# A change to a kernel

A Trainium2 kernel in raw Bass. Each change is traced through the code before it is run; then its result is given, and at the end why.

## The inputs

From the reference program:

~~~python
kernel_name = 'mk_audio_tower_d2_tok_audfeat512_r4_4d01a3'
~~~

The reference program's inputs, by name, type and shape:

~~~text
x: float32 [16, 750, 128]
L0_tok_kernel: float32 [3, 128, 384]
L0_attn_q_w: float32 [128, 128]
L0_attn_kv_w: float32 [256, 128]
L0_ffn_Wg: float32 [128, 8]
L0_ffn_W1: float32 [8, 128, 256]
L0_ffn_b1: float32 [8, 256]
L0_ffn_W2: float32 [8, 256, 128]
L0_ffn_b2: float32 [8, 128]
L1_attn_W_in: float32 [128, 512]
L1_attn_b_in: float32 [512]
L1_attn_Wq: float32 [64, 32]
L1_attn_Wk: float32 [64, 32]
L1_attn_Wv: float32 [64, 64]
L1_attn_W_out: float32 [512, 128]
L1_attn_b_out: float32 [128]
L1_ffn_gate_w: float32 [8, 128]
L1_ffn_gate_b: float32 [8]
L1_ffn_sw1: float32 [2, 512, 128]
L1_ffn_sb1: float32 [2, 512]
L1_ffn_sw2: float32 [2, 128, 512]
L1_ffn_sb2: float32 [2, 128]
L1_ffn_rw1: float32 [8, 512, 128]
L1_ffn_rb1: float32 [8, 512]
L1_ffn_rw2: float32 [8, 128, 512]
L1_ffn_rb2: float32 [8, 128]
~~~

## The kernel

This version passes the check below. Parts that the changes do not touch are left out, as marked.

~~~python
from contextlib import ExitStack
import concourse.bass as bass
from concourse import mybir
F32 = mybir.dt.float32
F32R = mybir.dt.float32r
ALU = mybir.AluOpType
ACT = mybir.ActivationFunctionType
AX = mybir.AxisListType
P = 128
B = 16
T_IN = 750
WINDOW = 3
T = T_IN - WINDOW + 1
HALF = T // 2
TILES = -(-T // P)
ROWS = [min(P, T - P * c) for c in range(TILES)]
LAST = ROWS[-1]
HALVES = [slice(0, HALF), slice(HALF, T)]
# ... lines 19 to 32 left out
def semaphores(nc, ctx, tag=""):
    made = []
    def clear():
        with nc.Block() as block:
            @block.sync
            def _(sp):
                for s in made:
                    sp.sem_clear(s)
        for s in made:
            nc.release_semaphore(s)
    def sem(name):
        made.append(nc.alloc_semaphore(f"{name}{tag}"))
        return made[-1]
    ctx.callback(clear)
# ... lines 47 to 58 left out
def normalize(pool, g, rows, b, centred, n):
    tiles = bass.ds(b * TILES, TILES)
# ... lines 61 to 65 left out
def take_statistics(dve, g, b, tiles):
    for c in tiles:
        at = bass.ds(b * TILES + c, 1)
# ... lines 69 to 79 left out
        sem = semaphores(nc, ctx, "_" + tag)
        def sb(name, shape):
            return ctx.enter_context(nc.sbuf_tensor(f"{name}_{tag}", shape, F32))
# ... lines 83 to 159 left out
def turn_tiles(pe, g, turn, rows):
    for c, n in enumerate(ROWS):
        last = pe.transpose(turn[:, c // 4, (c % 4) * P:(c % 4) * P + n], rows[0:n, c, :], g.ident[0:n, 0:n])
# ... lines 163 to 182 left out
def quasi_recurrent(nc, g, x, w):
    GATES = 3
    with ExitStack() as ctx:
        def sb(name, shape, dt=F32):
            return ctx.enter_context(nc.sbuf_tensor(name, shape, dt))
        sem = semaphores(nc, ctx)
# ... lines 189 to 209 left out
        with nc.Block() as block:
            @block.sync
            def _(sp):
                sp.dma_start(w_raw[:, :, :], w.rearrange("k d n -> d k n")).then_inc(w_loaded, 16)
                def load(b, slot):
                    if at_least(b, 2):
                        sp.wait_ge(x_turned, b - 1)
                    sp.dma_start(x_rows[:, slot, 0:full_in, :],
                                 x[bass.ds(b, 1), 0:full_in * P, :].rearrange("o (c p) d -> (o p) c d", p=P)
                                 ).then_inc(x_loaded[slot], 16)
                    sp.dma_start(x_rows[0:rows_in[-1], slot, full_in, :],
                                 x[bass.ds(b, 1), full_in * P:T_IN, :].rearrange("o p d -> (o p) d")
# ... lines 222 to 224 left out
            def _(pe):
# ... lines 226 to 234 left out
                def convolve(b, slot):
                    pe.wait_ge(x_split, b + 1)
                    for gate in range(GATES):
# ... lines 238 to 240 left out
                        for h, cols in enumerate(HALVES):
                            for k in range(WINDOW):
                                for j, (a, m) in enumerate([(w_hi, x_hi), (w_hi, x_lo), (w_lo, x_hi)]):
                                    last = pe.matmul(out[:, h, 0:HALF], a[:, k, gate * P:(gate + 1) * P],
# ... lines 245 to 247 left out
                def turn_back(b, slot):
# ... lines 249 to 251 left out
                    for c, n in enumerate(ROWS):
# ... lines 253 to 266 left out
            def _(act):
# ... lines 268 to 275 left out
                def open_gates(b, slot):
                    for gate, func in enumerate([ACT.Tanh, ACT.Sigmoid, ACT.Sigmoid]):
# ... lines 278 to 280 left out
                        act.activation(gates[:, slot, gate, :].rearrange("p (h n) -> p h n", h=2),
                                       conv[gate % 2][:, :, 0:HALF], func).then_inc(gate_done, 1)
                def keep(b, slot):
                    act.wait_ge(h_turned, b + 1)
                    act.copy(g.h[:, bass.ds(b * TILES, 4), :], turn_out[:, 0, :].rearrange("p (c d) -> p c d", c=4))
                    act.copy(g.h[:, bass.ds(b * TILES + 4, 1), :], turn_out[:, 1:2, 0:P])
                    act.copy(g.h[0:LAST, bass.ds(b * TILES + 5, 1), :], turn_out[0:LAST, 1:2, P:2 * P]
# ... lines 288 to 335 left out
HEADS = 8
DH = P // HEADS
GROUPS = 2
GH = HEADS // GROUPS
UNITS = B * GROUPS
VCOLS = DH + 1
LANE = 32
def attention_inputs(nc, g, w, q_parts, k_parts, v_rows):
    SCALE = float(P) ** -0.5
    with ExitStack() as ctx:
        def sb(name, shape, dt=F32):
            return ctx.enter_context(nc.sbuf_tensor(name, shape, dt))
        sem = semaphores(nc, ctx)
# ... lines 349 to 359 left out
        v_out = sb("v_out", [P, 2, GROUPS, TILES, GH, VCOLS])
# ... lines 361 to 369 left out
        with nc.Block() as block:
# ... lines 371 to 379 left out
            def _(pe):
                def turn_rows(b, slot):
# ... lines 382 to 384 left out
                    for c, n in enumerate(ROWS):
# ... lines 386 to 388 left out
                def project(b, slot):
                    pe.wait_ge(split, b + 1)
                    for j in range(2):
                        if at_least(b, 1):
                            pe.wait_ge(lo_done[j], b)
                        for h, cols in enumerate(HALVES):
                            for k, (a, m) in enumerate([(w_hi, y_hi), (w_hi, y_lo), (w_lo, y_hi)]):
                                last = pe.matmul(proj[j][:, h, 0:HALF], a[:, j, :], m[:, slot, cols],
# ... lines 397 to 400 left out
                    for c, n in enumerate(ROWS):
# ... lines 402 to 407 left out
                        turn_rows(b + 1, 1 - slot)
                    project(b, slot)
                turn_rows(0, 0)
                steps(pe, B, 2, step)
            @block.scalar
            def _(act):
                def round_y(b, slot):
                    act.wait_ge(turned, b + 1)
                    if at_least(b, 2):
                        act.wait_ge(v_done, b - 1)
                    act.copy(y_hi[:, slot, 0:512], turn[:, 0, :])
                    act.copy(y_hi[:, slot, 512:T], turn[:, 1, 0:T - 512]).then_inc(rounded, 1)
                def keep(b, slot):
                    if at_least(b, 2):
                        act.wait_ge(stored[slot], (b - slot) * (8 * STORES))
                    for j in range(2):
                        act.wait_ge(done[j], b + 1)
                        act.mul(out_hi[j][:, slot, :].rearrange("p (h n) -> p h n", h=2), proj[j][:, :, 0:HALF],
                                SCALE if j == 0 else 1.0).then_inc(hi_done[j], 1)
                    act.wait_ge(v_done, b + 1)
                    if not at_least(b, 1):
                        act.wait_ge(ones_set, 1)
                    for c, n in enumerate(ROWS):
                        last = act.copy(v_out[0:n, slot, :, c, :, 0:DH],
                                        v_proj[0:n, c // 4, (c % 4) * P:(c % 4 + 1) * P]
                                        .rearrange("p (a k d) -> p a k d", a=GROUPS, k=GH))
                    last.then_inc(v_kept, 1)
                def step(b, slot):
                    if before(b, B - 1):
                        round_y(b + 1, 1 - slot)
                    keep(b, slot)
                round_y(0, 0)
                steps(act, B, 2, step)
            @block.vector
            def _(dve):
                def split_y(b, slot):
                    dve.wait_ge(rounded, b + 1)
                    dve.tensor_tensor(y_lo[:, slot, 0:512], turn[:, 0, :], y_hi[:, slot, 0:512].bitcast(F32),
                                      ALU.subtract)
                    dve.tensor_tensor(y_lo[:, slot, 512:T], turn[:, 1, 0:T - 512],
                                      y_hi[:, slot, 512:T].bitcast(F32), ALU.subtract).then_inc(split, 1)
                def low(b, slot):
                    for j in range(2):
                        dve.wait_ge(hi_done[j], b + 1)
                        dve.scalar_tensor_tensor(
                            out=out_lo[j][:, slot, :].rearrange("p (h n) -> p h n", h=2), in0=proj[j][:, :, 0:HALF],
                            scalar=SCALE if j == 0 else 1.0,
                            in1=out_hi[j][:, slot, :].bitcast(F32).rearrange("p (h n) -> p h n", h=2),
                            op0=ALU.mult, op1=ALU.subtract).then_inc(lo_done[j], 1)
                def step(b, slot):
                    if before(b, B - 1):
                        split_y(b + 1, 1 - slot)
                    low(b, slot)
                split_y(0, 0)
                steps(dve, B, 2, step)
            @block.sync
            def _(sp):
                def save(b, slot):
                    asker = (b + B // 2) % B
                    for j, (dram, batch) in enumerate([(q_parts, b), (k_parts, asker)]):
                        sp.wait_ge(lo_done[j], b + 1)
                        for part, src in enumerate([out_hi[j], out_lo[j]]):
                            sp.dma_start(dram[part, bass.ds(batch * P, P), :], src[:, slot, :].bitcast(F32)
                                         ).then_inc(stored[slot], 16)
                    sp.wait_ge(v_kept, b + 1)
                    sp.dma_start(v_rows[bass.ds(asker * GROUPS, GROUPS), :, :].rearrange("g p n -> p g n"),
                                 v_out[:, slot, :, :, :, :].rearrange("p g c k d -> p g (c k d)")
                                 ).then_inc(stored[slot], 16)
                steps(sp, B, 2, save)
                for slot in range(2):
                    sp.wait_ge(stored[slot], 16 * STORES * (B // 2))
def cross_attention(nc, g, w):
    with ExitStack() as ctx:
        q_parts = nc.dram_tensor("q_parts", (2, UNITS * GH * DH, T), F32, kind="Internal").ap()
        k_parts = nc.dram_tensor("k_parts", (2, UNITS * GH * DH, T), F32, kind="Internal").ap()
        v_rows = nc.dram_tensor("v_rows", (UNITS, P, TILES * GH * VCOLS), F32, kind="Internal").ap()
        attention_inputs(nc, g, w, q_parts, k_parts, v_rows)
        def sb(name, shape, dt=F32):
            return ctx.enter_context(nc.sbuf_tensor(name, shape, dt))
        sem = semaphores(nc, ctx)
# ... lines 488 to 494 stand in the diff
        TAIL = T - WIDE_KEYS
        RING = 3
        SHARE = 6
        PROBES = SHARE * STEPS
# ... lines 499 to 505 stand in the diff
        max_rows = sb("max_rows", [GH * TILES, P], F32R)
        ones = sb("ones", [1, PAIRS, T])
        o_cols = sb("o_cols", [P, T])
        o_raw = sb("o_raw", [P, TILES, GH, VCOLS])
        o_rows = sb("o_rows", [P, TILES, GH, DH])
        inverse = sb("inverse", [P, TILES, GH, 1])
        score = [ctx.enter_context(nc.psum_tensor(f"score{k}", [P, 2, 512], F32)) for k in range(2)]
# ... lines 513 to 525 stand in the diff
                for k in range(GH):
                    out.append(("exp", s, k))
                    if s == 4 and k == 1 and before(u, UNITS - 1):
                        out.append(("max", s, k))
                if s == 2 and at_least(u, 1):
                    out.append(("out", s, GH))
            return out
        PER_UNIT = len(tiles_of(1))
        first_tile = [1]
        for u in range(UNITS):
            first_tile.append(first_tile[-1] + len(tiles_of(u)))
        assert PER_UNIT % 2 == 0 and all(first_tile[u] == u * PER_UNIT for u in range(1, UNITS))
        OUT_LAST = first_tile[UNITS]
        def spot(u, kind, s=0, k=0):
            names = [t if t[0] == "exp" else t[:1] for t in tiles_of(u)]
            at = names.index(("exp", s, k) if kind == "exp" else (kind,))
            if isinstance(u, int):
                return first_tile[u] + at, (first_tile[u] + at) % 2
            return u * PER_UNIT + at, at % 2
        def probe_of(i):
            group, kind = divmod(i, 3)
            j, rest = divmod(group, 2 * (TILES // 2))
            return (j, *divmod(rest, 2), kind)
        def ring_at(u, s, k):
            return u * PROBES + ((STEPS + EARLY) * SHARE + s * SHARE + k)
        def probes_in(u, s):
            ahead, chunk = (1, s + EARLY) if s < STEPS - EARLY else (2, s - (STEPS - EARLY))
            if not before(u, UNITS - ahead):
                return []
            return [(ahead, chunk * SHARE + k, ring_at(u, s, k)) for k in range(SHARE)]
        opening = [(0, i, i) for i in range(PROBES)] + [(1, i, PROBES + i) for i in range(EARLY * SHARE)]
# ... lines 557 to 563 stand in the diff
                    pool.tensor_tensor(o_rows[:, :, :, :], o_raw[:, :, :, 0:DH],
                                       inverse[:, :, :, :].broadcast_to([P, TILES, GH, DH]), ALU.mult
                                       ).then_inc(divided, 1)
                    pool.wait_ge(divided, u + 1)
                    for c0, n, rows in [(0, TILES - 1, P), (TILES - 1, 1, LAST)]:
                        at = (u // GROUPS) * TILES + c0
                        h = g.h[0:rows, at:at + n, :].rearrange("p c (d k) -> p c k d", k=HEADS)[
                            :, :, (u % GROUPS) * GH:(u % GROUPS + 1) * GH, :]
                        last = pool.tensor_tensor(h, h, o_rows[0:rows, c0:c0 + n, :, :], ALU.add)
                    last.then_inc(added, 1)
            @block.sync
            def _(sp):
                def load_qk(u, slot):
                    if at_least(u, SLOTS):
                        sp.wait_ge(tile_filled, u * PER_UNIT - (SLOTS - 1) * PER_UNIT)
                    for stack, dram, parts in [(q_stack, q_parts, (0, 0, 1)), (k_stack, k_parts, (0, 1, 0))]:
                        for r, part in enumerate(parts):
                            heads = dram[part, bass.ds(u * (GH * DH), GH * DH), :].rearrange(
                                "(j k d) n -> k d j n", j=PAIRS, k=2)
                            for k in range(2):
                                at = k * LOWER + r * DH
                                sp.dma_start(stack[slot][at:at + DH, :, 0:T].bitcast(F32), heads[k, :, :, :]
                                             ).then_inc(qk_loaded[slot], 16)
# ... lines 587 to 594 stand in the diff
                        at = k * LOWER + MAX_ROW
                        sp.dma_start(q_stack[slot][at:at + 1, :, :].bitcast(F32).rearrange("o j (c p) -> o (j c) p", p=P),
                                     max_rows[k * PAIRS * TILES:(k + 1) * PAIRS * TILES, :].bitcast(F32)
                                     ).then_inc(row_loaded, 16)
                def step(u, slot):
                    if before(u, UNITS - 2):
                        load_qk(u + 2, (slot + 2) % SLOTS)
                        load_v(u + 2, (slot + 2) % SLOTS)
# ... lines 603 to 611 stand in the diff
                        sp.dma_start(k_stack[slot][at:at + 1, :, :].bitcast(F32), ones[:, :, :]
                                     ).then_inc(ones_placed, 16)
                place_row(0, 1)
                steps3(sp, UNITS, 2, 3, step)
            @block.tensor
            def _(pe):
                def await_qk(u, slot):
                    if isinstance(u, int):
                        pe.wait_ge(qk_loaded[slot], 16 * QK_LOADS * (u // SLOTS + 1))
                    else:
                        pe.wait_ge(qk_loaded[slot], (u // SLOTS) * (16 * QK_LOADS) + 16 * QK_LOADS)
                def probe(u, slot, item):
                    ahead, i, at = item
                    its_slot = (slot + ahead) % SLOTS
                    j, pair, k, kind = probe_of(i)
                    if i == 0:
                        await_qk(u + ahead, its_slot)
                    if at_least(at, RING):
                        pe.wait_ge(used, at - (RING - 1))
                    rows = slice(k * LOWER, k * LOWER + MAX_ROW)
                    for c, keys, at_col in ([(2 * pair, slice(WIDE_KEYS, T), 0), (2 * pair + 1, slice(WIDE_KEYS, T), TAIL)]
                                            if kind == 2 else [(2 * pair + kind, slice(0, WIDE_KEYS), 0)]):
                        last = pe.matmul(ring[i % RING][0:ROWS[c], at_col:at_col + keys.stop - keys.start],
                                         q_stack[its_slot][rows, j, c * P:c * P + ROWS[c]],
                                         k_stack[its_slot][rows, j, keys], start=True, stop=True)
                    last.then_inc(filled, 1)
                def claim(at):
                    if at_least(at, 2):
                        pe.wait_ge(tile_used, at - 1)
                def score_two(u, slot, s, item):
                    at, tile = spot(u, "exp", s, item)
                    m, j = divmod(item, PAIRS)
                    half, pair = divmod(s, TILES // 2)
                    c = 2 * pair + m
                    claim(at)
                    for k in range(2):
                        rows = slice(k * LOWER, k * LOWER + MAX_ROW + 1)
                        last = pe.matmul(score[tile][0:ROWS[c], k, 0:HALF], k_stack[slot][rows, j, c * P:c * P + ROWS[c]],
                                         q_stack[slot][rows, j, HALVES[half]], start=True, stop=True)
                    last.then_inc(tile_filled, 1)
                def turn_max(unit, at, tile):
                    pe.wait_ge(negated, unit + 1)
                    claim(at)
                    pe.transpose(score[tile][0:GH * TILES, 0, 0:P], neg_max[:, :], g.ident[:, :]).then_inc(tile_filled, 1)
                def turn_out(unit, at, tile):
                    pe.wait_ge(o_copied, unit * 2 + 2)
                    claim(at)
                    for c, n in enumerate(ROWS):
                        last = pe.transpose(score[tile][0:n, c // 4, (c % 4) * P:(c % 4 + 1) * P],
                                            o_cols[:, c * P:c * P + n], g.ident[:, :])
                    last.then_inc(tile_filled, 1)
                def sum_one(u, slot, s, m):
                    half, pair = divmod(s, TILES // 2)
                    c = 2 * pair + m
                    if s == 0 and m == 0:
                        pe.wait_ge(v_loaded[slot], 16 * (u // SLOTS + 1) if isinstance(u, int) else
                                   (u // SLOTS) * 16 + 16)
                    pe.wait_ge(tile_used, spot(u, "exp", s, (m + 1) * PAIRS - 1)[0] + 1)
# ... lines 670 to 677 stand in the diff
                def step(u, slot):
                    pe.wait_ge(row_loaded, u * (16 * ROW_LOADS) + 16 * ROW_LOADS)
                    if not at_least(u, 1):
                        pe.wait_ge(ones_placed, 16 * 2 * SLOTS)
                    for s in range(STEPS):
                        todo = probes_in(u, s)
                        def some(n):
                            for item in todo[:n]:
                                probe(u, slot, item)
                            del todo[:n]
                        def sums(m):
                            if s:
                                sum_one(u, slot, s - 1, m)
                            elif at_least(u, 1):
                                sum_one(u - 1, (slot + 2) % SLOTS, STEPS - 1, m)
                        score_two(u, slot, s, 0)
                        some(2)
                        score_two(u, slot, s, 1)
                        some(1)
                        sums(0)
                        if s == 4 and before(u, UNITS - 1):
                            turn_max(u + 1, *spot(u, "max"))
                        score_two(u, slot, s, 2)
                        some(2)
                        score_two(u, slot, s, 3)
                        some(1)
                        sums(1)
# ... lines 705 to 710 stand in the diff
                for item in opening[PROBES:]:
                    probe(0, 0, item)
                steps3(pe, UNITS, 2, 3, step)
                for m in range(2):
                    sum_one(UNITS - 1, (UNITS - 1) % SLOTS, STEPS - 1, m)
                turn_out(UNITS - 1, OUT_LAST, OUT_LAST % 2)
            @block.vector
            def _(dve):
                def take(u, item):
                    ahead, i, at = item
                    unit = u + ahead
                    j, pair, k, kind = probe_of(i)
                    if i == 0 and at_least(unit, 1):
                        dve.wait_ge(negated, unit)
                    dve.wait_ge(filled, at + 1)
                    if kind == 2:
                        dve.tensor_reduce(part_max[:, k, j, 2 * pair:2 * pair + 2, 1],
                                          ring[i % RING][:, 0:2 * TAIL].rearrange("p (c n) -> p c n", c=2),
                                          AX.X, ALU.max).then_inc(used, 1)
                    else:
                        c = 2 * pair + kind
                        dve.tensor_reduce(part_max[0:ROWS[c], k, j, c, 0:1], ring[i % RING][0:ROWS[c], :],
                                          AX.X, ALU.max).then_inc(used, 1)
                    if i == PROBES - 1:
                        dve.wait_ge(used, at + 1)
                        dve.tensor_reduce(neg_max[:, :], part_max[:, :, :, :, :].rearrange("p k j c h -> p (k j c) h"),
                                          AX.X, ALU.max, negate=True).then_inc(negated, 1)
                def invert(at):
                    dve.wait_ge(tile_used, at + 1)
                    dve.reciprocal(inverse[:, :, :, :], o_raw[:, :, :, DH:VCOLS]).then_inc(inverted, 1)
                def step(u, slot):
                    for s in range(STEPS):
                        if s == 4 and at_least(u, 1):
# ... lines 744 to 750 stand in the diff
                    take(0, item)
                steps3(dve, UNITS, 2, 3, step)
                invert(OUT_LAST)
            @block.scalar
            def _(act):
                def copy_o(u, half):
                    act.wait_ge(pv_done, u * STEPS + (half + 1) * (STEPS // 2))
                    act.copy(o_cols[:, HALVES[half]], o_sum[:, 0:HALF]).then_inc(o_copied, 1)
                def keep_out(unit, at, tile):
                    act.wait_ge(tile_filled, at + 1)
                    if at_least(unit, 1):
                        act.wait_ge(added, unit)
                    else:
                        act.wait_ge(padded, 1)
                    o = score[tile][:, :, :].rearrange("p b (c k e) -> p (b c) k e", k=GH, e=LANE)
                    act.copy(o_raw[:, 0:TILES - 1, :, :], o[:, 0:TILES - 1, :, 0:VCOLS])
                    act.copy(o_raw[0:LAST, TILES - 1:TILES, :, :], o[0:LAST, TILES - 1:TILES, :, 0:VCOLS]
                             ).then_inc(tile_used, 1)
                def keep_max(unit, at, tile):
                    act.wait_ge(tile_filled, at + 1)
                    if at_least(unit, 1):
                        act.wait_ge(row_loaded, unit * (16 * ROW_LOADS))
                    act.copy(max_rows[:, :], score[tile][0:GH * TILES, 0, 0:P]).then_inc(tile_used, 1)
                def step(u, slot):
                    for kind, s, k in tiles_of(u):
                        if kind == "max":
                            keep_max(u + 1, *spot(u, "max"))
                            continue
                        if kind == "out":
                            keep_out(u - 1, *spot(u, "out"))
                            continue
                        at, tile = spot(u, "exp", s, k)
                        m, j = divmod(k, PAIRS)
                        n = ROWS[2 * (s % (TILES // 2)) + m]
                        act.wait_ge(tile_filled, at + 1)
                        if at_least(u, 1) or s >= 2:
                            act.wait_ge(pv_done, u * STEPS + (s - 1))
                        act.activation(probs[0:n, s % 2, m, 2 * j:2 * j + 2, :], score[tile][0:n, :, 0:HALF], ACT.Exp
                                       ).then_inc(tile_used, 1)
                        if k == 0 and s == 1 and at_least(u, 1):
                            copy_o(u - 1, 1)
                        if k == 0 and s == 4:
                            copy_o(u, 0)
                keep_max(0, 0, 0)
                steps3(act, UNITS, 2, 3, step)
                copy_o(UNITS - 1, 1)
                keep_out(UNITS - 1, OUT_LAST, OUT_LAST % 2)
E_N = 8
AT = P - E_N
WIDE = AT + P
def router_logits(nc, g, wg_hi, wg_lo, bias, logits, tag, keep=None):
    with ExitStack() as ctx:
        def sb(name, shape, dt=F32):
            return ctx.enter_context(nc.sbuf_tensor(f"{name}_{tag}", shape, dt))
        def ps(name, shape):
            return ctx.enter_context(nc.psum_tensor(f"{name}_{tag}", shape, F32))
        sem = semaphores(nc, ctx, "_" + tag)
        rows = sb("r_rows", [P, 2, TILES, P]) if keep is None else None
        def rows_of(b):
            return rows[:, b % 2, :, :] if keep is None else keep[:, b * TILES:(b + 1) * TILES, 0:P]
        y_hi = sb("r_hi", [P, 2, T], F32R)
        y_lo = sb("r_lo", [P, 2, T], F32R)
        kept = sb("r_kept", [P, T])
        turn = [ps(f"r_turn{k}", [P, 2, 512]) for k in range(2)]
        sums = ps("r_sums", [P, 2, 512])
        back = ps("r_back", [P, 2, 4, P])
        OWN, SHIFTED = 2, 4
        centred, pool_ready, act_ready = sem("r_centred"), sem("r_pool_ready"), sem("r_act_ready")
        cleared, ready, turned, rounded, split, done, sums_kept, sums_turned = (
            sem("r_" + s) for s in ("cleared", "ready", "turned", "rounded", "split", "done", "sums_kept",
                                    "sums_turned"))
        with nc.Block() as block:
            @block.gpsimd
            def _(pool):
                for part in (wg_hi, wg_lo):
                    for around in (part[:, 0, 0:AT], part[:, 0, AT + E_N:WIDE]):
                        pool.memset(around.bitcast(F32), 0.0).then_inc(cleared, 1)
                pool.memset(logits[:, :, :, :], 0.0).then_inc(cleared, 1)
                for b in range(B):
                    if b >= 2 and keep is None:
# ... lines 831 to 839 left out
            def _(pe):
# ... lines 841 to 848 left out
                pe.wait_ge(cleared, 5)
                for b in range(B):
# ... lines 851 to 854 left out
                    for h, cols in enumerate(HALVES):
                        for i, (a, m) in enumerate([(wg_hi, y_hi), (wg_hi, y_lo), (wg_lo, y_hi)]):
                            last = pe.matmul(sums[:, h, 0:HALF], a[:, 0, cut], m[:, b % 2, cols],
# ... lines 858 to 860 left out
                for c, n in enumerate(ROWS):
# ... lines 862 to 883 left out
            def _(dve):
# ... lines 885 to 900 left out
                dve.tensor_copy(kept[:, :].rearrange("p (h n) -> p h n", h=2), sums[:, :, 0:HALF]).then_inc(sums_kept, 1)
                dve.wait_ge(cleared, 5)
# ... lines 903 to 911 left out
def route(nc, g, logits, gates, k_tokens, k_experts, tag, later):
    N = B * TILES
    with ExitStack() as ctx:
        def sb(name, shape, dt=F32):
            return ctx.enter_context(nc.sbuf_tensor(f"{name}_{tag}", shape, dt))
        peak = sb("peak", [P, N])
        probs = logits
# ... lines 919 to 926 left out
        sem = semaphores(nc, ctx, "_" + tag)
# ... lines 928 to 932 left out
        with nc.Block() as block:
# ... lines 934 to 996 left out
            def _(pe):
                later.first(pe)
                pe.wait_ge(copied, 1)
                src = gate[:, :, :] if k_experts else probs[:, :, :, :].rearrange("p c b e -> p c (b e)")
# ... lines 1001 to 1005 left out
def gated_ffn(nc, g, w1_hi, w1_lo, b1, w2_hi, w2_lo, b2, shared_b2, blocks, shared, gates, out, tag):
# ... lines 1007 to 1025 left out
    with ExitStack() as ctx:
        def sb(name, shape, dt=F32):
            return ctx.enter_context(nc.sbuf_tensor(f"{name}_{tag}", shape, dt))
        def ps(name, shape):
            return ctx.enter_context(nc.psum_tensor(f"{name}_{tag}", shape, F32))
        sem = semaphores(nc, ctx, "_" + tag)
# ... lines 1032 to 1049 left out
        def sum_of(slot, item, h):
            place = (slot + item) % 2 if ITEMS % 2 else item % 2
            return down[place][h][:, 0:HALF]
        with nc.Block() as block:
            @block.sync
            def _(sp):
                def fetch(b, slot):
                    for e in range(E_N):
# ... lines 1058 to 1065 left out
                        sp.dma_start(gate[:, e % G_RING, :],
                                     gates[bass.ds(b * E_N + e, 1), :].broadcast_to([P, T])
                                     ).then_inc(gate_in[e % G_RING], 16)
                def store(b):
                    sp.wait_ge(returned, b * 2 + 2)
                    sp.dma_start(out[bass.ds(b, 1), 0:(TILES - 1) * P, :].rearrange("o (c p) d -> (o p) c d", p=P),
                                 g.h[:, bass.ds(b * TILES, TILES - 1), :]).then_inc(stored, 16)
                    sp.dma_start(out[bass.ds(b, 1), (TILES - 1) * P:T, :].rearrange("o p d -> (o p) d"),
                                 g.h[0:LAST, bass.ds(b * TILES + (TILES - 1), 1), :].rearrange("p o d -> p (o d)")
# ... lines 1075 to 1101 left out
            def _(pe):
                def turn_rows(b, slot, part):
# ... lines 1104 to 1107 left out
                    for c in range(3 * part, 3 * part + 3):
                        last = pe.transpose(turn[:, (c % 3) * P:(c % 3) * P + ROWS[c]], rows[0:ROWS[c], c, :],
                                            g.ident[0:ROWS[c], 0:ROWS[c]])
                    last.then_inc(turned, 1)
                def widen(b, slot, k):
                    for h, cols in enumerate(HALVES):
                        if at_least(b, 1) or k:
                            pe.wait_ge(gelu_done, b * (2 * UP) + (2 * k - 1 + h))
                        for i, (a, m) in enumerate([(w1_hi, y_hi), (w1_hi, y_lo), (w1_lo, y_hi)]):
                            last = pe.matmul(up[h][:, 0:HALF], a[:, k, :], m[:, slot, cols],
# ... lines 1118 to 1129 left out
                def turn_back(b, slot, part):
# ... lines 1131 to 1134 left out
                    for c in range(3 * part, 3 * part + 3):
                        last = pe.transpose(back[0:ROWS[c], c % 3, :], acc[:, slot, c * P:c * P + ROWS[c]],
# ... lines 1137 to 1158 left out
            def _(act):
# ... lines 1160 to 1165 left out
                def step(b, slot):
                    for k in range(UP):
                        if at_least(b, 1) or k >= 2:
                            act.wait_ge(lo_done, b * UP + (k - 1))
                        for h, cols in enumerate(HALVES):
                            act.wait_ge(up_done, b * (2 * UP) + (2 * k + 1 + h))
                            act.activation(hid[:, k % 2, cols], up[h][:, 0:HALF], ACT.Gelu,
# ... lines 1173 to 1183 left out
            def _(dve):
# ... lines 1185 to 1211 left out
                def give_back(b, part):
                    dve.wait_ge(turned_back, b * 2 + (part + 1))
                    for c0, c1, n in [(0, 3, P)] if part == 0 else [(3, 5, P), (5, 6, LAST)]:
                        h = g.h[0:n, bass.ds(b * TILES + c0, c1 - c0), :]
# ... lines 1216 to 1238 left out
def load_small(nc, loads, tag):
    clears = [c for _, _, c in loads if c is not None]
    with ExitStack() as ctx:
        sem = semaphores(nc, ctx, "_" + tag)
        done, cleared = sem("small_loaded"), sem("small_cleared")
        with nc.Block() as block:
            @block.vector
            def _(dve):
                for c in clears:
                    dve.memset(c, 0.0).then_inc(cleared, 1)
            @block.sync
            def _(sp):
                if clears:
                    sp.wait_ge(cleared, len(clears))
# ... lines 1253 to 1255 left out
def expert_choice(nc, g, w, records, d, e):
# ... lines 1257 to 1259 left out
    with ExitStack() as ctx:
        def sb(name, shape, dt=F32):
            return ctx.enter_context(nc.sbuf_tensor(name, shape, dt))
# ... lines 1263 to 1269 left out
        with ExitStack() as inner:
            wg_hi = inner.enter_context(nc.sbuf_tensor("c_wg_hi", [P, 1, WIDE], F32R))
            wg_lo = inner.enter_context(nc.sbuf_tensor("c_wg_lo", [P, 1, WIDE], F32R))
            logits = inner.enter_context(nc.sbuf_tensor("c_logits", [P, TILES, B, E_N], F32))
# ... lines 1274 to 1299 left out
    def sb(name, shape, dt=F32):
        return ctx.enter_context(nc.sbuf_tensor(name, shape, dt))
# ... lines 1302 to 1309 left out
    def sb(name, shape, dt=F32):
        return ctx.enter_context(nc.sbuf_tensor(name, shape, dt))
# ... lines 1312 to 1328 left out
    def sb(name, shape, dt=F32):
        return ctx.enter_context(nc.sbuf_tensor(f"l_{name}", shape, dt))
    sem = semaphores(nc, ctx, "_l")
# ... lines 1332 to 1349 left out
        sem(s) for s in ("turned", "evacuated", "lo_done", "widened", "shared_out", "bias_cleared", "bias_stored"))
# ... lines 1351 to 1367 left out
        at, n = SMALL_AT[name]
# ... lines 1369 to 1557 left out
def slice_attention(nc, g, d, slots):
    with ExitStack() as ctx:
        def sb(name, shape, dt=F32):
            return ctx.enter_context(nc.sbuf_tensor(name, shape, dt))
        sem = semaphores(nc, ctx)
# ... lines 1563 to 1615 left out
        with nc.Block() as block:
# ... lines 1617 to 1653 left out
            def _(pe):
# ... lines 1655 to 1658 left out
                def k_proj(b, slot, j):
# ... lines 1660 to 1662 left out
                    for h, cols in enumerate(HALVES):
                        for i, (a, m) in enumerate([(wqk_hi, y_hi), (wqk_hi, y_lo), (wqk_lo, y_hi)]):
                            last = pe.matmul((PA, PB)[j][:, h, 0:HALF], a[:, 1, j * P:(j + 1) * P], m[:, slot, cols],
                                             start=(i == 0), stop=(i == 2))
                    last.then_inc(k_done, 1)
                def q_proj(b, slot, part):
                    free(pe, f"q{part}", b)
                    c0, n_tiles = Q_PARTS[part]
                    for c in range(c0, c0 + n_tiles):
                        n, at = ROWS[c], c - c0
# ... lines 1673 to 1678 left out
                def k_turn(b, part):
# ... lines 1680 to 1683 left out
                    for c in range(c0, c0 + n_tiles):
                        at = c - c0
                        for j in range(2):
                            last = pe.transpose((PB, PC)[part][0:ROWS[c], at // 2, (at % 2) * HS + j * P:
                                                               (at % 2) * HS + (j + 1) * P],
                                                k_exp[:, j, c * P:c * P + ROWS[c]], g.ident[:, :])
                    last.then_inc(k_turned, 1)
                def ky_sum(b, slot):
# ... lines 1692 to 1695 left out
                    for c, n in enumerate(ROWS):
# ... lines 1697 to 1707 left out
                def q_turn(b, slot, j):
# ... lines 1709 to 1711 left out
                    for c, n in enumerate(ROWS):
# ... lines 1713 to 1716 left out
                def output(b):
# ... lines 1718 to 1721 left out
                    for c, n in enumerate(ROWS):
# ... lines 1723 to 1753 left out
            def _(dve):
# ... lines 1755 to 1757 left out
                def k_peak(b, j):
                    dve.wait_ge(k_done, b * 2 + (j + 1))
                    dve.tensor_reduce(k_neg[:, j:j + 1], (PA, PB)[j][:, :, 0:HALF], AX.XY, ALU.max, negate=True
# ... lines 1761 to 1797 left out
                def add(b):
                    dve.wait_ge(out_done, b + 1)
                    for c0, c1, n in [(0, 4, P), (4, 5, P), (5, 6, LAST)]:
                        h = g.h[0:n, bass.ds(b * TILES + c0, c1 - c0), :]
# ... lines 1802 to 1835 left out
            def _(act):
# ... lines 1837 to 1849 left out
                def k_exps(b, slot, j):
# ... lines 1851 to 1853 left out
                    act.activation(k_exp[:, j, :].rearrange("p (h n) -> p h n", h=2), (PA, PB)[j][:, :, 0:HALF],
# ... lines 1855 to 1902 left out
        def sb(name, shape, dt=F32):
            return ctx.enter_context(nc.sbuf_tensor(f"p_{name}", shape, dt))
        def ps(name, shape):
            return ctx.enter_context(nc.psum_tensor(f"p_{name}", shape, F32))
        sem = semaphores(nc, ctx, "_p")
# ... lines 1908 to 2024 left out
def experts(nc, g, records, slots, sums, rows, places, second, table, w1_hi, w1_lo, w2_hi, w2_lo, b1, b2, out):
# ... lines 2026 to 2041 left out
    with ExitStack() as ctx:
        def sb(name, shape, dt=F32):
            return ctx.enter_context(nc.sbuf_tensor(f"m_{name}", shape, dt))
        def ps(name, shape):
            return ctx.enter_context(nc.psum_tensor(f"m_{name}", shape, F32))
        sem = semaphores(nc, ctx, "_x")
# ... lines 2048 to 2088 left out
        with nc.Block() as block:
            @block.sync
            def _(sp):
# ... lines 2092 to 2097 left out
                def fetch_weights(i):
# ... lines 2099 to 2101 left out
                    sp.dma_start(weights[:, i % WEIGHTS, :].bitcast(F32),
                                 records[bass.ds(owner, 1), :, :].rearrange("o p c -> (o p) c")
# ... lines 2104 to 2140 left out
            def _(pool):
                for k in range(TOP):
# ... lines 2143 to 2147 left out
                    for n in range(N):
                        top = ROWS[n % TILES]
                        if n % 4 == 0 and n + N * k:
                            pool.wait_ge(hid_used, min((n + N * k) * 7 // 8, starts[routed_at[0]] - 2 * TURN))
                        pool.indirect_dma_start(out=slots, out_offset=bass.IndirectOffsetOnAxis(
                            ap=places[0:top, k, n:n + 1], axis=0), in_=rows[0:top, n, :], in_offset=None
                            ).then_inc(scattered, 16)
                for i in range(ROUTED):
                    pool.wait_ge(returned, routed_at[i] + 1)
                    for q in range(SUB):
                        pool.indirect_dma_start(out=sums, out_offset=bass.IndirectOffsetOnAxis(
# ... lines 2159 to 2293 left out
def mixture(nc, g, e, records, slots, out):
    N = B * TILES
    with ExitStack() as ctx:
        def sb(name, shape, dt=F32):
            return ctx.enter_context(nc.sbuf_tensor(name, shape, dt))
# ... lines 2299 to 2303 left out
        with ExitStack() as inner:
            logits = inner.enter_context(nc.sbuf_tensor("e_logits", [P, TILES, B, E_N], F32))
# ... lines 2306 to 2348 left out
~~~

## The check

Each version is built for the chip and then run in the instruction-level simulator with its race detector on. The run must end, and the outputs must be finite and agree with the reference within bounds. A version can fail by a data race, a semaphore race, a deadlock, NaN or inf, wrong values, a read of memory that it has not written, or a refusal by the build. The simulator fills memory that was never written with NaN and refuses most reads of bytes that still belong to an earlier tile. The race detector takes semaphore waits and drains, with what follows from them, as order. Queue order serves between TensorE's matmuls and transposes, except in the row-tile case below; on another engine it does not order a compute instruction's write after an earlier compute instruction's read, whatever the distance. It also counts as data races, when nothing orders them, two engines on one PSUM bank and 32-partition quadrant, reads included; two matmuls from different row tiles of one tiling mode into one bank and quadrant; and two Pool instructions in which different Q7 cores both read or both write the same 16 partitions, the cores being counted from each operand's start partition. A wait on an engine's compute instruction covers its earlier compute instructions. Most reads of SBUF or PSUM bytes last written under another tensor's name are refused, padding included.

## Change 1, to the kernel above

~~~diff
--- before.py
+++ after.py
@@ -488,7 +488,8 @@
         SLOTS = 3
         PAIRS = GH // 2
         LOWER = P // 2
-        MAX_ROW = 3 * DH
+        FILL = 3 * DH
+        MAX_ROW = LOWER - 1
         PAD = TILES * P
         STEPS = 2 * (TILES // 2)
         WIDE_KEYS = 512
@@ -499,7 +500,7 @@
         EARLY = 2
         q_stack = [sb(f"q_stack{k}", [P, PAIRS, PAD], F32R) for k in range(SLOTS)]
         k_stack = [sb(f"k_stack{k}", [P, PAIRS, T], F32R) for k in range(SLOTS)]
-        v_sb = [sb(f"v_sb{k}", [P, TILES, GH, VCOLS]) for k in range(SLOTS)]
+        v_sb = [sb(f"v_sb{k}", [P, TILES, GH * VCOLS + LANE - VCOLS]) for k in range(SLOTS)]
         probs = sb("probs", [P, 2, 2, GH, HALF])
         part_max = sb("part_max", [P, 2, PAIRS, TILES, 2])
         neg_max = sb("neg_max", [P, GH * TILES])
@@ -513,13 +514,14 @@
         ring = [ctx.enter_context(nc.psum_tensor(f"to_dve{k}", [P, 512], F32)) for k in range(RING)]
         o_sum = ctx.enter_context(nc.psum_tensor("o_sum", [P, 512], F32))
         qk_loaded = [sem(f"qk_loaded{k}") for k in range(SLOTS)]
+        cleared, v_filled = [sem(f"cleared{k}") for k in range(SLOTS)], sem("v_filled")
         v_loaded = [sem(f"v_loaded{k}") for k in range(SLOTS)]
         ones_made, ones_placed, zeroed, padded = sem("ones_made"), sem("ones_placed"), sem("zeroed"), sem("o_padded")
         filled, used = sem("ring_filled"), sem("ring_used")
         negated, row_loaded = sem("negated"), sem("row_loaded")
         tile_filled, tile_used, pv_done = sem("tile_filled"), sem("tile_used"), sem("pv_done")
         o_copied, inverted, divided, added = sem("o_copied"), sem("inverted"), sem("divided"), sem("added")
-        QK_LOADS, ROW_LOADS = 12, 2
+        QK_LOADS, ROW_LOADS, CLEARS = 12, 2, 4
         def tiles_of(u):
             out = []
             for s in range(STEPS):
@@ -557,7 +559,20 @@
         with nc.Block() as block:
             @block.gpsimd
             def _(pool):
+                def clear(slot):
+                    for stack in (q_stack, k_stack):
+                        pool.memset(stack[slot][P - 32:P, :, :].bitcast(F32), 0.0).then_inc(cleared[slot], 1)
+                clear(0)
+                clear(1)
+                clear(2)
+                pool.wait_ge(cleared[0], CLEARS)
+                pool.wait_ge(cleared[1], CLEARS)
+                pool.wait_ge(cleared[2], CLEARS)
+                for slot in range(SLOTS):
+                    pool.memset(v_sb[slot][:, :, GH * VCOLS:], 1.0).then_inc(v_filled, 1)
+                pool.wait_ge(v_filled, SLOTS)
                 pool.memset(ones[:, :, :], 1.0).then_inc(ones_made, 1)
+                pool.wait_ge(ones_made, 1)
                 pool.memset(o_raw[96:P, TILES - 1, :, :], 1.0).then_inc(padded, 1)
                 for u in range(UNITS):
                     pool.wait_ge(inverted, u + 1)
@@ -587,8 +602,9 @@
                 def load_v(u, slot):
                     if at_least(u, SLOTS):
                         sp.wait_ge(pv_done, u * STEPS - (SLOTS - 1) * STEPS)
-                    sp.dma_start(v_sb[slot][:, :, :, :].rearrange("p c k d -> p (c k d)"),
-                                 v_rows[bass.ds(u, 1), :, :].rearrange("o p n -> (o p) n")).then_inc(v_loaded[slot], 16)
+                    sp.dma_start(v_sb[slot][:, :, 0:GH * VCOLS],
+                                 v_rows[bass.ds(u, 1), :, :].rearrange("o p (c n) -> (o p) c n", c=TILES)
+                                 ).then_inc(v_loaded[slot], 16)
                 def place_row(slot, ready):
                     sp.wait_ge(tile_used, ready)
                     for k in range(2):
@@ -603,9 +619,11 @@
                     if before(u, UNITS - 1):
                         place_row((slot + 1) % SLOTS, spot(u, "max")[0] + 1)
                 for k in range(2):
+                    sp.wait_ge(cleared[k], CLEARS)
                     load_qk(k, k)
                     load_v(k, k)
                 sp.wait_ge(ones_made, 1)
+                sp.wait_ge(cleared[2], CLEARS)
                 for slot in range(SLOTS):
                     for k in range(2):
                         at = k * LOWER + MAX_ROW
@@ -670,8 +688,8 @@
                     if m == 0 and pair == 0 and (at_least(u, 1) or half):
                         pe.wait_ge(o_copied, u * 2 + half)
                     for head in range(GH):
-                        last = pe.matmul(o_sum[head * LANE:head * LANE + VCOLS, 0:HALF],
-                                         v_sb[slot][0:ROWS[c], c, head, :], probs[0:ROWS[c], s % 2, m, head, :],
+                        last = pe.matmul(o_sum[head * LANE:(head + 1) * LANE, 0:HALF],
+                                         v_sb[slot][0:ROWS[c], c, head * VCOLS:head * VCOLS + LANE], probs[0:ROWS[c], s % 2, m, head, :],
                                          start=(c == 0), stop=(c == TILES - 1))
                     if m == 1:
                         last.then_inc(pv_done, 1)
@@ -705,6 +723,7 @@
                         if s == 2 and at_least(u, 1):
                             turn_out(u - 1, *spot(u, "out"))
                 pe.wait_ge(zeroed, 2)
+                pe.wait_ge(v_filled, SLOTS)
                 for item in opening[:PROBES]:
                     probe(0, 0, item)
                 turn_max(0, 0, 0)
@@ -744,7 +763,11 @@
                             invert(spot(u, "out")[0])
                         for item in probes_in(u, s):
                             take(u, item)
-                dve.memset(part_max[:, :, :, :, :], 0.0).then_inc(zeroed, 1)
+                for slot in range(SLOTS):
+                    for stack in (q_stack, k_stack):
+                        dve.memset(stack[slot][32:LOWER, :, :].bitcast(F32), 0.0).then_inc(cleared[slot], 1)
+                    if slot == 0:
+                        dve.memset(part_max[:, :, :, :, :], 0.0).then_inc(zeroed, 1)
                 dve.memset(o_sum[:, :], 0.0).then_inc(zeroed, 1)
                 dve.wait_ge(zeroed, 2)
                 for item in opening:
~~~

### Trace

1. The diff, hunk by hunk.
- Hunk 1: adds `FILL` (unused in the printed lines); `MAX_ROW` goes from 3·16 = 48 to `LOWER - 1` = 63. It feeds the `rows` slices in `probe` and `score_two` and the row that `place_row` and the ones DMA write.
- Hunk 2: `v_sb` becomes [128, 6, 68 + 15 = 83] fp32.
- Hunk 3: new semaphores `cleared[0..2]` and `v_filled`; `CLEARS` = 4.
- Hunk 4 (Pool): memsets of partitions 96:128 of `q_stack` and `k_stack`, waits on `cleared`, memsets of `v_sb[slot][:, :, 68:]` to 1.0, waits on `v_filled` and `ones_made`.
- Hunk 5: `load_v` writes columns 0:68 of each of the six tiles.
- Hunk 6: SP waits on `cleared[k]` before the first loads and on `cleared[2]` before the ones rows.
- Hunk 7: the `sum_one` matmul writes 32 partitions per head from a 32-column stationary operand.
- Hunk 8: PE waits on `v_filled`.
- Hunk 9 (DVE): memsets of partitions 32:64 of both stacks; the `part_max` memset moves inside the loop.

2. Rows of the stacks. `load_qk` writes `at = k*64 + r*16`: rows 0:48 and 64:112. The max row and the ones row are now 63 and 127. `probe` contracts rows 0:63 and 64:127; `score_two` contracts 0:64 and 64:128. Are rows 48:63 and 112:127 written before the first read? DVE clears 32:64 and Pool clears 96:128, over the full free extent of each stack, under the stacks' own names. Nothing overwrites 48:63 or 112:127 later, so they hold zeros and add nothing to the product. Row 63 of `q_stack` is outside the probe slice and inside the score slice, as row 48 was, so the max term keeps its meaning.

3. Counts on `cleared`. Each slot gets two increments from Pool and two from DVE, total 4 = `CLEARS`. Every wait is for 4, the final value, so no partial set of increments can meet it. Pool waits for DVE's part; DVE's six memsets come before any DVE wait, so there is no cycle. `zeroed` still receives two increments (`part_max` at slot 0, `o_sum`), matching `wait_ge(zeroed, 2)` on PE and DVE.

4. Clears against the DMAs that overwrite them. Rows 32:48 and 96:112 are written by both memset and `load_qk`. Slots 0 and 1: `sp.wait_ge(cleared[k], CLEARS)` stands before `load_qk(k, k)`. Slot 2 is first loaded in `step` at u = 0 (`load_qk(2, 2)`), after `sp.wait_ge(cleared[2], CLEARS)`. The ones DMA into rows 63 and 127 of all three `k_stack` slots and `place_row(0, 1)` also follow those three waits. PE reads a slot only after `qk_loaded[slot]`, whose DMAs were issued after the wait, so the zero rows are ordered before PE's reads by what follows from the waits.

5. Pool neighbours, first group. `clear(0)`, `clear(1)`, `clear(2)` issue six memsets with no wait between them. Could different Q7 cores write the same 16 partitions? All six start at partition 96 and span 32 partitions; counted from the start partition, cores 0 and 1 take 96:112 and 112:128 in every one. The same core meets the same partitions each time, so these six do not conflict.

6. Pool neighbours, second group. The `v_sb` memsets start at partition 0, where cores 6 and 7 write 96:128, the partitions that cores 0 and 1 wrote in step 5. The three `pool.wait_ge(cleared[·], CLEARS)` lines separate the groups. The three `v_sb` memsets share one mapping. Next is `ones` on partition 0 (core 0, same core as before), after `wait_ge(v_filled, SLOTS)`. Then `o_raw[96:P, ...]` starts at 96, again cores 0 and 1, against the `v_sb` memsets on cores 6 and 7: `pool.wait_ge(v_filled, SLOTS)` orders them, and `wait_ge(ones_made, 1)` adds to it. The Trainium skill, GPSIMD Engine Reference, warns that consecutive Pool instructions are no barrier between cores; each change of mapping here has a semaphore wait. After `o_raw`, the first `tensor_tensor` waits on `inverted` ≥ 1, which follows `tile_used`, then `keep_out` for unit 0 with `act.wait_ge(padded, 1)`, so that chain is intact.

7. DVE neighbours. The memsets hit six different tensors plus `part_max` and `o_sum`; no two overlap. Each starts at partition 32 with 32 partitions, one whole quadrant, fp32 view of an fp32r tensor. DVE's 32:64 and Pool's 96:128 are disjoint bytes.

8. `v_sb`. DRAM row length is 6·4·17 = 408; `(c n)` with c = 6 gives n = 68, matching `0:GH * VCOLS`. `v_out` was flattened as `(c k d)`, so head h sits at columns 17h:17h+17. The stationary slice is 17h:17h+32: head 0 0:32, head 1 17:49, head 3 51:83, the last ending exactly at 83. Columns 68:83 are written only by the Pool memset, all partitions and tiles; the DMA runs of 68 elements do not touch them, so memset and `load_v` are disjoint. PE's read of them is ordered by `pe.wait_ge(v_filled, SLOTS)`, which precedes the first probe. The matmul reads rows 0:`ROWS[c]` (128, or 108 for c = 5) as before. The DMA carries 128·6 runs over 16 engines, 48 each, far below the descriptor limit, and still one increment of 16 on `v_loaded`.

9. `o_sum`. Head h writes partitions 32h:32h+32, one quadrant each, start partitions 0, 32, 64, 96, 374 columns in one bank. Each quadrant has its own group with `start` at c = 0. Partitions 17:32 of each quadrant now hold finite sums of a neighbouring head's V columns or of ones, not the zeros of the memset. Do they reach an output? `copy_o` moves all 128 partitions, `turn_out` transposes them into columns, and `keep_out` takes only `0:VCOLS` of each lane of 32. The extra rows are sums of probabilities times finite values, so no inf enters the transpose, and they are dropped.

10. Row tiles on PE. The probe and score matmuls start at partitions 0 and 64 with 63 or 64 rows, inside the 64-row tile that 48 and 49 rows also needed. In `score_two`, k = 0 and k = 1 write banks 0 and 1 of `score[tile]`. In `probe`, both matmuls of kind 2 use one k; reuse of a ring bank by another k waits on `used`. For i = 0, 3, 6 the bank is `ring[0]`, with `wait_ge(used, at - 2)` before the second and third. No two row tiles meet in one bank unordered.

11. Space. `v_sb` grows by 3·6·15·4 = 1080 bytes a partition; PSUM is unchanged. Four more semaphores; the total is left out.

12. Weighing. No step ended in a fault. The riskiest new access is the change of Q7 mapping on partitions 96:128 between the stack clears, the `v_sb` memsets and the `o_raw` memset, closed by the waits on `cleared` and `pool.wait_ge(v_filled, SLOTS)`; next is the overlap of clears with `load_qk` on slot 2, closed by `sp.wait_ge(cleared[2], CLEARS)`. What remains possible is a build objection to the 63-row operand or the memsets into fp32r tensors, which the printed lines do not show. The version is expected to pass.

Verdict before the run: it passes the check (chance of passing: 80 in 100).

### Result

The version passed the check. It also gave the right result on a Trainium2 chip.

## Why change 1 passed

A near version failed with a data race:

~~~text
RaceCondition: Serialization hazard (Pool instruction with Q7 core 0 writing SBUF partitions 96-111 then Pool instruction with Q7 core 6 writing SBUF partitions 96-111): the earlier instruction is Pool instruction #43 and engine Pool is only synchronized with Pool instructions through #41 when the current instruction issues; two Q7 cores both reading, or both writing, the same 16 SBUF partitions at the same time can corrupt data and hang the Pool engine (seen on trn2 hardware). Make the Pool engine wait for the earlier instruction's completion before it issues the current one.
Earlier instruction:
[cut]
~~~

From that version to this one:

~~~diff
--- before.py
+++ after.py
@@ -564,9 +564,14 @@
                         pool.memset(stack[slot][P - 32:P, :, :].bitcast(F32), 0.0).then_inc(cleared[slot], 1)
                 clear(0)
+                clear(1)
+                clear(2)
+                pool.wait_ge(cleared[0], CLEARS)
+                pool.wait_ge(cleared[1], CLEARS)
+                pool.wait_ge(cleared[2], CLEARS)
                 for slot in range(SLOTS):
                     pool.memset(v_sb[slot][:, :, GH * VCOLS:], 1.0).then_inc(v_filled, 1)
+                pool.wait_ge(v_filled, SLOTS)
                 pool.memset(ones[:, :, :], 1.0).then_inc(ones_made, 1)
-                clear(1)
-                clear(2)
+                pool.wait_ge(ones_made, 1)
                 pool.memset(o_raw[96:P, TILES - 1, :, :], 1.0).then_inc(padded, 1)
                 for u in range(UNITS):
~~~

The weakest place was the Pool queue. The rule comes from the message: two Q7 cores both writing the same 16 SBUF partitions at once can corrupt data and hang Pool, even in different tensors. Cores count from the operand's start partition. The clears `stack[slot][P - 32:P, :, :]` start at 96, so core 0 writes partitions 96-111; the memsets `v_sb[slot][:, :, GH * VCOLS:]` start at 0, so core 6 writes them.

The near version put the `v_sb` memsets directly after `clear(0)` with no wait. The message's order, core 0 then core 6 on 96-111, fits that pair. Pool was synchronized through #41 and the earlier instruction is #43, likely the second memset of `clear(0)`; the instruction text is cut.

The passing version groups all three clears, then `pool.wait_ge(cleared[0], CLEARS)` and its two siblings let them complete before the `v_sb` memsets. `pool.wait_ge(v_filled, SLOTS)` does the same before `o_raw[96:P, ...]`, which returns to cores 0 and 1. The near version also lacked a wait at the change back, `v_sb` to `clear(1)`; that run stopped earlier and does not show it. The Trainium skill, GPSIMD Engine Reference, states that consecutive Pool instructions are no barrier between cores. The chip run gave the right result.

The trace in hindsight. The forecast was right. Steps 5 and 6 decided it: they counted cores from the start partition (0 and 1 for the clears at 96, 6 and 7 for `v_sb` on 96:128) and found a wait at each change of mapping, the pair the near version's message describes. Step 11 left the semaphore total open on left-out lines. Step 10's 64-row tile for 63 rows and step 7's legality of the fp32-view memsets rested on builder behaviour not printed. The result settles these doubts of steps 11 and 12: the build accepted all three, and the chip gave the right result. No run shown here removes only `pool.wait_ge(ones_made, 1)`.

To carry over. When Pool memsets with different start partitions are added in sequence, work out which Q7 core writes each 16 partitions, counting from each operand's start partition. Check for a Pool wait or an explicit drain that covers the earlier instruction, directly or by what follows from other waits, wherever the core for the same partitions changes, even across different tensors.
